# A change to a kernel

A Trainium2 kernel in raw Bass. Each change is traced through the code before it is run; then its result is given, and at the end why.

## The inputs

The reference program's inputs, by name, type and shape:

~~~text
x: float32 [128, 128, 64]
adj: float32 [128, 128, 128]
nodemask: float32 [128, 128]
L0_gnn_W1: float32 [128, 192]
L0_gnn_b1: float32 [192]
L0_gnn_W2: float32 [192, 64]
L0_gnn_b2: float32 [64]
L1_gnn_W0: float32 [64, 128]
L1_gnn_b0: float32 [128]
L1_gnn_W1: float32 [128, 128]
L1_gnn_b1: float32 [128]
L1_gnn_W2: float32 [128, 128]
L1_gnn_b2: float32 [128]
L1_gnn_Wout: float32 [128, 64]
L1_gnn_bout: float32 [64]
L2_gnn_weight: float32 [64, 64]
L2_gnn_bias: float32 [64]
L2_gnn_gamma: float32 [64]
L2_gnn_beta: float32 [64]
L3_gnn_t: float32 []
L3_gnn_W1: float32 [128, 64]
L3_gnn_b1: float32 [64]
L3_gnn_W2: float32 [64, 64]
L3_gnn_b2: float32 [64]
L3_gnn_E1: float32 [128, 64]
L3_gnn_be1: float32 [64]
L3_gnn_E2: float32 [64, 1]
L3_gnn_be2: float32 [1]
~~~

## The kernel

This version passes the check below. Parts that the changes do not touch are left out, as marked.

~~~python
import concourse.bass as bass
from concourse import mybir
from contextlib import ExitStack
F32 = mybir.dt.float32
F16 = mybir.dt.float16
I32 = mybir.dt.int32
ALU = mybir.AluOpType
ACT = mybir.ActivationFunctionType
AX = mybir.AxisListType
def gnn_stack_kernel(nc, a, out):
    B, N, F = a["x"].shape
    H = a["L0_gnn_W2"].shape[0]
    D1 = a["L1_gnn_W0"].shape[1]
    GS = 4
    NG = B // GS
# ... lines 16 to 19 left out
    SS = 5
    MAXR = -(-N // SC)
    MINC = 2
    NC = MAXR - MINC - 1
    MAXC = MAXR
    DIV, SH = 13108, 16
    RING = 4
    EPS = 1e-5
    KEY = 257.0
    XC = 512
    NXC = B * F // XC
    GX = XC // F
    ctx = ExitStack()
    with ctx:
        def sb(name, shape, dt=F32):
            return ctx.enter_context(nc.sbuf_tensor(name, shape, dt))
        def sem(name):
            return ctx.enter_context(nc.semaphore(name))
        x = sb("x_all", [N, B * F])
# ... lines 39 to 44 stand in the diff
        key_i = sb("key_i", [N, MAXC + 1], I32)
        slot_key = sb("slot_key", [N, MAXC + 1])
        before16 = sb("before16", [N, N], F16)
        row_i = sb("row_i", [N, N], I32)
        row16 = sb("row16", [N, N], F16)
        row_slots = sb("row_slots", [1, N], F16)
        cand_i = sb("cand_i", [N, NC], I32)
        cand = sb("cand", [N, NC])
        eps_col = sb("eps_col", [N, 1])
        w1a = sb("w1a", [F, H])
        w1b = sb("w1b", [F, H])
        wac = sb("wac", [F + 1, 2 * H])
        wmax = sb("wmax", [N, 1])
        wmax_all = sb("wmax_all", [N, 1])
        wexp = sb("wexp", [N, 1])
        wscale = sb("wscale", [N, 1])
        unscale = sb("unscale", [N, 1])
        w2a = sb("w2a", [N, F])
        w2b = sb("w2b", [H - N + 1, F])
# ... lines 64 to 76 left out
        nm_in = sb("nm_in", [B, N])
        nm = sb("nm", [N, B])
        rcnt = sb("rcnt", [N, 1])
        cnt_col = sb("cnt_col", [N, 1])
        bn6 = sb("bn6", [N, B, 6])
        var = sb("var", [N, B])
        dif = sb("dif", [N, B])
        msum = sb("msum", [N, B])
        std = sb("std", [N, B])
        rstd = sb("rstd", [N, B])
        nmr = sb("nmr", [N, B])
        adj_in = sb("adj_in", [N, 2, GS * N])
        sgn = sb("sgn", [N, GS * N], F16)
        mask = sb("mask", [N, 2, GS * N], F16)
        CH = SC * N
        work = sb("work", [N, 2 * (B * F + 4 * XC)], F16)
        y = work[:, 0:2 * B * F].bitcast(F32)
        tmp = work[:, 2 * B * F:].bitcast(F32).rearrange("p (a c) -> p a c", c=XC)
        places = [0]
        def place(size):
            places[0] += size
            assert places[0] <= 2 * (B * F + 4 * XC)
# ... lines 99 to 104 left out
        host = sb("host", [N, 2, GS * N], F16)
        past = sb("past", [N, GS * N], F16)
        ranks2 = sb("ranks2", [N, GS * N], F16)
        degp = sb("degp", [N, GS])
        over = sb("over", [N, GS, NC])
        over_i = sb("over_i", [N, GS, NC], I32)
        rows_i = sb("rows_i", [N, GS, NC], I32)
        rows_or = sb("rows_or", [N, GS, NC], F16)
        nfull = sb("nfull", [N, GS])
        own = sb("own", [N, GS])
        left = sb("left", [N, GS])
        left_i = sb("left_i", [N, GS], I32)
        pieces_i = sb("pieces_i", [N, GS], I32)
        pieces = sb("pieces", [N, GS], F16)
        pad = sb("pad", [N, GS])
        start = sb("start", [N, GS])
        end = sb("end", [N, GS])
        shift = sb("shift", [N, GS])
        chunks = sb("chunks", [1, B], I32)
# ... lines 124 to 130 stand in the diff
        acc2 = sb("acc2", [N, 4 * H])
        hm = sb("hm", [N, 2, H])
        hm2 = sb("hm2", [N, 2, H])
        hmTa = sb("hmTa", [N, 2, N])
        hmTb = sb("hmTb", [H - N + 1, 2, GS * N])
        hn = sb("hn", [N, 2, (GS + 1) * F])
        hT = hT0
        msg = adj_in
        hid = acc[:, 0:2, 0:GS * N]
        upd = acc[:, 2:4, 0:GS * F]
        ss = sb("ss", [N, B])
        stat = acc2[:, 0:6 * F].rearrange("p (k f) -> p k f", f=F)
        bank = [ctx.enter_context(nc.psum_tensor(f"bank{n}", [N, 512], F32)) for n in range(8)]
        adj_v = a["adj"].rearrange("b i j -> i b j")
        x_v = a["x"].rearrange("b n f -> n b f")
        out_v = out.rearrange("b n f -> n b f")
        x3 = x[:, :].rearrange("p (b f) -> p b f", f=F)
        ds = bass.ds
        s_w0 = sem("layer0_weights_loaded")
# ... lines 150 to 168 left out
        def spread(ap, n):
            return ap.unsqueeze(0).broadcast_to([N, n])
        loads0 = [
            (w1a[:, :], a["L0_gnn_W1"][0:F, :]), (w1b[:, :], a["L0_gnn_W1"][F:2 * F, :]),
            (wac[F:F + 1, 0:H], row(a["L0_gnn_b1"], H)),
            (w2a[:, :], a["L0_gnn_W2"][0:N, :]), (w2b[0:H - N, :], a["L0_gnn_W2"][N:H, :]),
            (w2b[H - N:H - N + 1, :], row(a["L0_gnn_b2"], F)),
# ... lines 176 to 196 left out
        def layernorm_scales(dve, n):
# ... lines 198 to 200 left out
            v.tensor_tensor(dif[:, :], m0, m1, ALU.subtract)
# ... lines 202 to 206 left out
            v.tensor_tensor(var[:, :], var[:, :], dif[:, :], ALU.add).then_inc(s_var64, 1)
            dve.wait_ge(s_std, n)
            v.reciprocal(rstd[:, :], std[:, :]).then_inc(s_rstd, 1)
            dve.wait_ge(s_rstd, n)
            v.scalar_tensor_tensor(out=nmr[:, :], in0=msum[:, :], scalar=-0.5, in1=rstd[:, :],
                                   op0=ALU.mult, op1=ALU.mult).then_inc(s_ln, 1)
        def stats(b):
            return nc.vector.bn_stats(bn6[:, ds(b, 1), :].rearrange("p a t -> p (a t)"), x[:, ds(b * F, F)])
        with nc.Block() as block:
            @block.sync
            def _(sp):
                load_adj(sp, 0, 0)
                for n in range(4):
                    sp.dma_start(x3[:, 32 * n:32 * n + 32, :], x_v[:, 32 * n:32 * n + 32, :]).then_inc(s_x[n], 16)
                load_adj(sp, 1, 1)
                for dst, src in loads:
                    sp.dma_start(dst, src).then_inc(s_w, 16)
            @block.gpsimd
            def _(pool):
# ... lines 226 to 237 stand in the diff
                                base=0, pattern=[[1, N]], channel_multiplier=-1).then_inc(s_pstep, 1)
                pool.wait_ge(s_pstep, 2)
                g.affine_select(out=rankw[:, :], in_=rankw[:, :], compare_op=ALU.not_equal, fill=KEY,
                                base=0, pattern=[[-1, N]], channel_multiplier=1)
                g.memset(ones16[:, :], 1.0)
                g.memset(ones[:, :], 1.0)
                g.memset(eps_col[:, :], EPS)
                g.memset(hn[:, :, 0:F], 0.0)
                g.iota(row_i[:, :], pattern=[[1, N]], base=0, channel_multiplier=0)
                g.iota(cand_i[:, :], pattern=[[1, NC]], base=MINC, channel_multiplier=0)
                g.iota(key_i[:, :], pattern=[[SC, MAXC + 1]], base=int(KEY), channel_multiplier=0)\
                 .then_inc(s_const, 1)
                pool.wait_ge(s_wmax, 1)
                g.partition_all_reduce(wmax_all[:, :], wmax[:, :], N, bass.bass_isa.ReduceOp.max)\
                 .then_inc(s_wall, 1)
            @block.scalar
            def _(act):
                for dst, src in loads0:
# ... lines 256 to 259 left out
            def _(pe):
                pe.wait_ge(s_const, 1)
                pe.wait_ge(s_w0, ALL_W0)
                nc.tensor.transpose(bank[0][:, 0:N], nm_in[:, :], ident[:, :]).then_inc(s_nmT, 1)
                pe.wait_ge(s_nm, 1)
                nc.tensor.matmul(bank[1][:, 0:B], ones[:, :], nm[:, :], start=True, stop=True).then_inc(s_cnt, 1)
            @block.vector
            def _(dve):
# ... lines 268 to 275 left out
                v.memset(wac[F:F + 1, H:2 * H], 0.0)
                def x_stats(n):
                    dve.wait_ge(s_x[n], 16)
                    for b in range(n * B // 4, (n + 1) * B // 4):
# ... lines 280 to 284 left out
                settled(v.tensor_tensor(wac[0:F, 0:H], w1a[:, :], w1b[:, :], ALU.add))
                v.tensor_copy(wac[0:F, H:2 * H], w1b[:, :])
                settled(v.tensor_scalar(wac[:, 0:H], wac[:, 0:H], -1.0, None, ALU.mult))
# ... lines 288 to 291 left out
                v.tensor_copy(nm[:, :], bank[0][:, 0:B]).then_inc(s_nm, 1)
                dve.wait_ge(s_cnt, 1)
                settled(v.tensor_reduce(cnt_col[:, :], bank[1][:, 0:B], AX.X, ALU.add))
# ... lines 295 to 313 left out
        s_mask = sem("mask_made")
        s_rank = sem("ranks_made")
        s_rs = sem("ranks_copied")
        s_deg = sem("degree_row_copied")
        s_dc = sem("degree_columns_made")
        s_rows = sem("rows_per_candidate_made")
        s_sum = sem("rows_per_candidate_summed")
        s_nop = sem("slot_count_step")
        s_n = sem("slot_counts_ready")
        s_st = sem("first_host_rows_made")
        s_first = sem("first_host_rows_copied")
        s_host = sem("host_rows_ready")
        s_rkT = sem("transposed_ranks_made")
        s_rankT = sem("transposed_ranks_copied")
        s_hr = sem("host_ranks_made")
        s_hostT = sem("host_ranks_copied")
        s_rs2 = sem("host_slot_ranks_made")
        s_h = sem("h_normalised")
        s_hTp = sem("h_transposed")
# ... lines 333 to 338 stand in the diff
        s_done = [sem(f"edges_in_bank{k}") for k, *_ in OWN]
        s_free = [sem(f"bank{k}_summed") for k, *_ in OWN]
        s_half = sem("neighbour_sums_paired")
        s_hm = sem("neighbour_sum_ready")
        s_T = sem("sum_transposed")
        s_hmT = sem("sum_transpose_copied")
# ... lines 345 to 351 stand in the diff
        def pe_adj(pe, g, p, use):
            pe.wait_ge(s_adj[p], use * 16 + 16)
            pe.wait_ge(s_hostT, g)
            pe.wait_ge(s_h, g + 1)
            for q in range(GS):
                last = nc.tensor.transpose(pA3[:, q * N:(q + 1) * N], adj_in[:, p, q * N:(q + 1) * N], ident[:, :])
            last.then_inc(s_adjTp, 1)
            for q in range(GS):
                last = nc.tensor.transpose(pH[0:F, q * N:(q + 1) * N], h0[:, q * F:(q + 1) * F], ident[:, :])
            last.then_inc(s_hTp, 1)
        def pe_rank(pe, g, p):
            pe.wait_ge(s_mask, g + 1)
            pe.wait_ge(s_hT, g + 1)
            nc.tensor.matmul(pA3[:, :], rankw[:, :], mask[:, p, :], start=True, stop=True)
            nc.tensor.matmul(pDeg[F:F + 1, :], ones16[:, 0:1], mask[:, p, :], start=True, stop=True)\
              .then_inc(s_rank, 1)
        def pe_degrees(pe, g, p):
            pe.wait_ge(s_mask, g + 1)
            pe.wait_ge(s_host, g)
            for q in range(GS):
                last = nc.tensor.matmul(pSmall[:, q:q + 1], mask[:, p, q * N:(q + 1) * N], ones16[:, 0:1],
                                        start=True, stop=True)
            last.then_inc(s_dc, 1)
        def pe_sum_rows(pe, g):
            pe.wait_ge(s_rows, g + 1)
            nc.tensor.matmul(pSmall, ones16[:, :], rows_or[:, :, :].rearrange("p q c -> p (q c)"),
                             start=True, stop=True).then_inc(s_sum, 1)
        def pe_first_rows(pe, g):
            pe.wait_ge(s_n, g + 1)
            nc.tensor.matmul(pSmall[:, 0:GS], before16[:, :], pieces[:, :], start=True, stop=True).then_inc(s_st, 1)
        def pe_rank_nodes(pe, g, p):
            pe.wait_ge(s_rs, g + 1)
            for q in range(GS):
                last = nc.tensor.matmul(pA3[:, q * N:(q + 1) * N], mask[:, p, q * N:(q + 1) * N], rankw[:, :],
                                        start=True, stop=True)
            last.then_inc(s_rkT, 1)
        def pe_host_ranks(pe, g, p):
            pe.wait_ge(s_rankT, g + 1)
            pe.wait_ge(s_host, g + 1)
            pe.wait_ge(s_deg, g + 1)
            for q in range(GS):
                cols = slice(q * N, (q + 1) * N)
                nc.tensor.matmul(pA3[:, cols], rankT[:, cols], host[:, p, cols], start=True, stop=False)
                nc.tensor.matmul(pA3[:, cols], ones16[0:1, :], row_slots[:, :], start=False, stop=True)
                last = nc.tensor.matmul(pH[:, cols], host[:, p, cols], ident16[:, :], start=True, stop=True)
# ... lines 397 to 414 stand in the diff
            nc.tensor.matmul(pT[0:H - N, N:2 * N], hm[:, q % 2, N:H], ident[:, :], start=True, stop=False)
            nc.tensor.matmul(pT[0:H - N, N:2 * N], hm2[:, q % 2, N:H], part, start=False, stop=True)\
              .then_inc(s_T, 1)
        def pe_update(pe, b, g, p, q):
            pe.wait_ge(s_hmT, b + 1)
            pe.wait_ge(s_deg, g + 1)
            pe.wait_ge(s_x0, b)
            if known(b) and b == 0:
                pe.wait_ge(s_n, 2)
            nc.tensor.matmul(pU, hmTa[:, q % 2, :], w2a[:, :], start=True, stop=False)
            nc.tensor.matmul(pU, hmTb[:, p, q * N:(q + 1) * N], w2b[:, :], start=False, stop=True).then_inc(s_W2, 1)
        def ring_place(eng, pos, chunk):
            eng.reg_alu(pos, chunk, RING - 1, ALU.bitwise_and)
            eng.reg_mul(pos, pos, CH)
            return eng.snap(pos, min_val=0, max_val=(RING - 1) * CH)
        def pe_chunk(pe, q, banks, node, regs):
            cnt, prev, full_prev, pos = regs
            pe.reg_mov(prev, cnt)
            pe.reg_add(cnt, cnt, 1)
            at = ring_place(pe, pos, prev)
            for k, n_bank, first, slots in banks:
                ps = bank[n_bank]
                pe.wait_ge(s_free[k], full_prev if k == 2 else prev)
                for e, part in enumerate((ac_hi, ac_lo)):
                    nc.tensor.matmul(ps[:, 0:slots * H].rearrange("p (t h) -> p t h", t=slots), node,
                                     part[:, q, 0:H].unsqueeze(1).broadcast_to([N, slots, H]),
# ... lines 441 to 443 left out
                for t in range(slots):
                    hot = onehot[:, ds(at + (first + t) * N, N)]
                    for e, part in enumerate((ac_hi, ac_lo)):
                        last = nc.tensor.matmul(ps[:, t * H:(t + 1) * H], hot, part[:, q, H:2 * H],
                                                start=False, stop=(e == 1 and t == slots - 1))
                last.then_inc(s_done[k], 1)
        def pe_slots(pe, b, g, u, q, regs, between):
            pe.wait_ge(s_lo, b + 1)
# ... lines 452 to 459 left out
        def around(i, body, *more):
            for u in range(2):
                g = 2 * i + u
                for q in range(GS):
                    nxt = None if known(g) and g == NG - 1 else g + 1
# ... lines 465 to 475 left out
        def act_adj(act, g, p):
            act.wait_ge(s_adjTp, g + 1)
            nc.scalar.activation(adjT[:, ds(g * (GS * N), GS * N)], pA3[:, :], ACT.Copy)
            nc.scalar.activation(sgn[:, :], pA3[:, :], ACT.Sign).then_inc(s_sg, 1)
            act.wait_ge(s_sg, g + 1)
            nc.scalar.activation(mask[:, p, :], sgn[:, :], ACT.Relu).then_inc(s_mask, 1)
            act.wait_ge(s_hTp, g + 1)
            nc.scalar.activation(hT0[0:F, p, :], pH[0:F, :], ACT.Copy).then_inc(s_hT, 1)
        def act_h(act, g):
            act.wait_ge(s_hTp, g)
            for q in range(GS):
                last = nc.scalar.activation(h0[:, q * F:(q + 1) * F], x[:, ds((g * GS + q) * F, F)], ACT.Relu,
                                            bias=nmr[:, ds(g * GS + q, 1)], scale=rstd[:, ds(g * GS + q, 1)])
            last.then_inc(s_h, 1)
        def act_rank(act, g, p):
            act.wait_ge(s_rank, g + 1)
            for t in range(SC):
                last = nc.scalar.activation(rs[:, p, :, t, :], pA3[:, :].rearrange("p (q j) -> p q j", q=GS),
                                            ACT.Copy, bias=-float(t))
# ... lines 495 to 497 left out
            act.wait_ge(s_first, g + 1)
            for q in range(GS):
                cols = slice(q * N, (q + 1) * N)
                last = nc.scalar.activation(rankT[:, cols], pA3[:, cols], ACT.Identity, bias=shift[:, q:q + 1])
            last.then_inc(s_rankT, 1)
        def act_host_ranks(act, g, p):
            act.wait_ge(s_hr, g + 1)
            nc.scalar.activation(ranks2[:, :], pA3[:, :], ACT.Copy)
            nc.scalar.activation(hostT[:, p, :], pH[:, :], ACT.Copy).then_inc(s_hostT, 1)
            act.wait_ge(s_hostT, g + 1)
            for t in range(SS):
                last = nc.scalar.activation(rs2[:, p, :, t, :], ranks2[:, :].rearrange("p (q j) -> p q j", q=GS),
                                            ACT.Copy, bias=-float(t))
            last.then_inc(s_rs2, 1)
        def act_degrees(act, g, p, updates):
            act.wait_ge(s_rank, g + 1)
            if updates is not None:
                act.wait_ge(s_W2, updates)
            nc.scalar.activation(hmTb[F:F + 1, p, :], pDeg[F:F + 1, :], ACT.Copy).then_inc(s_deg, 1)
# ... lines 517 to 533 stand in the diff
            nc.scalar.activation(hmTa[:, q % 2, :], pT[:, 0:N], ACT.Copy, scale=unscale[:, 0:1])
            nc.scalar.activation(hmTb[0:H - N, p, q * N:(q + 1) * N], pT[0:H - N, N:2 * N], ACT.Copy,
                                 scale=unscale[0:H - N, 0:1]).then_inc(s_hmT, 1)
        def dve_rows(dve, g):
            v = nc.vector
            dve.wait_ge(s_dc, g + 1)
            v.tensor_scalar(degp[:, :], pSmall[:, 0:GS], float(SS - 1), None, ALU.add).then_inc(s_nop, 1)
            dve.wait_ge(s_nop, 12 * g + 1)
            v.tensor_tensor(over[:, :, :], degp[:, :].unsqueeze(2).broadcast_to([N, GS, NC]),
                            cand[:, :].unsqueeze(1).broadcast_to([N, GS, NC]), ALU.subtract).then_inc(s_nop, 1)
            dve.wait_ge(s_nop, 12 * g + 2)
            v.tensor_scalar(over_i[:, :, :], over[:, :, :], float(SS - 1), float(DIV), ALU.max, ALU.mult)\
             .then_inc(s_nop, 1)
            dve.wait_ge(s_nop, 12 * g + 3)
            v.tensor_scalar(rows_i[:, :, :], over_i[:, :, :], SH, None, ALU.arith_shift_right).then_inc(s_nop, 1)
            dve.wait_ge(s_nop, 12 * g + 4)
            v.tensor_copy(rows_or[:, :, :], rows_i[:, :, :]).then_inc(s_rows, 1)
        def dve_counts(dve, g, p):
            v = nc.vector
            dve.wait_ge(s_sum, g + 1)
            v.tensor_scalar(over[:, :, :], pSmall.rearrange("p (q c) -> p q c", q=GS), float(N), None, ALU.is_gt)\
# ... lines 555 to 561 left out
            v.tensor_tensor(left[:, :], degp[:, :], own[:, :], ALU.subtract).then_inc(s_nop, 1)
# ... lines 563 to 572 left out
        def dve_first_rows(dve, g, p):
            dve.wait_ge(s_st, g + 1)
            dve.wait_ge(s_host, g)
            nc.vector.tensor_copy(start[:, :], pSmall[:, 0:GS])
            nc.vector.tensor_tensor(end[:, :], pSmall[:, 0:GS], pieces[:, :], ALU.add)
            nc.vector.scalar_tensor_tensor(out=shift[:, :], in0=pSmall[:, 0:GS], scalar=float(SS), in1=own[:, :],
                                           op0=ALU.mult, op1=ALU.subtract).then_inc(s_first, 1)
# ... lines 580 to 586 left out
            nc.vector.tensor_tensor(host[:, p, :], host[:, p, :], past[:, :], ALU.subtract).then_inc(s_host, 1)
# ... lines 588 to 590 left out
        def dve_slots(dve, b, g, u, q, regs, between):
# ... lines 592 to 597 left out
            def own_chunk():
                dve.reg_mov(full_prev, full)
                dve.reg_add(full, full, 1)
                for k, n_bank, _, slots in OWN:
                    sums = acc[:, q, (k % 2) * 2 * H:(k % 2) * 2 * H + slots * H]
# ... lines 603 to 609 left out
                    nc.vector.scalar_tensor_tensor(out=sums, in0=bank[n_bank][:, 0:slots * H], scalar=0.0, in1=sums,
                                                   op0=ALU.min, op1=ALU.add).then_inc(s_free[k], 1)
            def shared_chunk():
                for k, n_bank, _, slots in SHARED:
                    sums = acc2[:, (k % 2) * 2 * H:(k % 2) * 2 * H + slots * H]
                    ps = bank[n_bank][:, 0:slots * H]
# ... lines 616 to 625 left out
            at = count()
            dve.wait_ge(s_rs2, g + 1)
            dve_onehot(rs2[:, u, q, :, :], SS, 0, at)
            own_chunk()
            at = count()
            if not (known(b) and b == B - 1):
                g1, p1, q1 = group_of(b, g, u, q, -1)
                dve.wait_ge(s_rs, g1 + 1)
                dve_onehot(rs[:, p1, q1, :, :], SC, 0, at)
                dve.wait_ge(s_acc0, b + 2)
                dve.wait_ge(s_n, g1 + 1)
                dve.reg_load(count_reg, chunks[0:1, ds(b + 1, 1)])
            between()
            dve.wait_ge(s_hm, b)
            shared_chunk()
        def dve_update(dve, b):
            xb = x[:, ds(b * F, F)]
            dve.wait_ge(s_x0, b)
            dve.wait_ge(s_W2, b + 1)
# ... lines 645 to 654 stand in the diff
            pool.reg_add(total, total, n)
            for k, *_ in SHARED:
                pool.wait_ge(s_free[k], total)
            for t in (acc[:, q, :], acc2[:, :]):
                last = nc.gpsimd.tensor_tensor(t[:, 0:2 * H], t[:, 0:2 * H], t[:, 2 * H:4 * H], ALU.add)
            last.then_inc(s_half, 1)
            pool.wait_ge(s_half, b + 1)
            nc.gpsimd.tensor_tensor(hm[:, q % 2, :], acc[:, q, 0:H], acc[:, q, H:2 * H], ALU.add)
            nc.gpsimd.tensor_tensor(hm2[:, q % 2, :], acc2[:, 0:H], acc2[:, H:2 * H], ALU.add).then_inc(s_hm, 1)
        with nc.Block() as block:
            @block.sync
            def _(sp):
                with sp.Fori(1, NI) as i:
                    for p in range(2):
                        sp.wait_ge(s_adjTp, 2 * i + p - 1)
                        load_adj(sp, 2 * i + p, p)
            @block.tensor
            def _(pe):
                regs = [pe.alloc_register(f"pe_{r}") for r in ("chunk", "chunk_before", "own_before", "ring_place")]
                pe.reg_mov(regs[0], 0)
                pe.reg_mov(regs[2], 0)
                pe_adj(pe, 0, 0, 0)
                pe_rank(pe, 0, 0)
# ... lines 678 to 684 stand in the diff
                def step(b, g, u, q, nxt, p, use):
                    if nxt is not None:
                        if q == 0:
                            pe_adj(pe, nxt, p, use)
                        if q == 3:
                            pe_rank_nodes(pe, nxt, p)
# ... lines 691 to 696 stand in the diff
                            pe_update(pe, b - 2, *group_of(b, g, u, q, 2))
                        if nxt is not None:
                            if q == 0:
                                pe_rank(pe, nxt, p)
                                pe_degrees(pe, nxt, p)
                            if q == 1:
                                pe_sum_rows(pe, nxt)
                            if q == 2:
                                pe_first_rows(pe, nxt)
                            if q == 3:
                                pe_host_ranks(pe, nxt, p)
                    pe_slots(pe, b, g, u, q, regs, between)
                all_iterations(pe, step)
                pe_transpose_sum(pe, B - 1, NG - 1, 1, 3)
                pe_update(pe, B - 2, NG - 1, 1, 2)
                pe_update(pe, B - 1, NG - 1, 1, 3)
            @block.scalar
            def _(act):
                act_h(act, 0)
                act_adj(act, 0, 0)
                act_h(act, 1)
# ... lines 718 to 724 stand in the diff
                def step(b, g, u, q, nxt, p, use):
                    if nxt is not None:
                        if q == 0:
                            act_adj(act, nxt, p)
                        if q == 1:
                            act_rank(act, nxt, p)
                        if q == 2:
                            act_degrees(act, nxt, p, None if known(nxt) and nxt < 2 else GS * nxt - GS)
                    if not (known(b) and b + 2 >= B):
                        act_ac(act, b + 2, (q + 2) % GS)
                    if not (known(b) and b + 1 >= B):
                        act_init(act, b + 1, *group_of(b, g, u, q, -1))
                    if q == 1 and not (known(g) and g + 2 >= NG):
# ... lines 738 to 743 stand in the diff
                        act_host_ranks(act, nxt, p)
                all_iterations(act, step)
                act_sum(act, B - 1, 1, 3)
            @block.vector
            def _(dve):
                regs = [dve.alloc_register(f"dve_{r}")
                        for r in ("chunk", "chunk_before", "own", "own_before", "ring_place", "slot_chunks")]
                dve.reg_mov(regs[0], 0)
                dve.reg_mov(regs[2], 0)
                dve_rows(dve, 0)
                dve_counts(dve, 0, 0)
                dve_first_rows(dve, 0, 0)
                dve.wait_ge(s_rs, 1)
                dve_onehot(rs[:, 0, 0, :, :], SC, 0, 0)
                dve.wait_ge(s_acc0, 1)
                dve.wait_ge(s_n, 1)
                dve.reg_load(regs[5], chunks[0:1, 0:1])
                def step(b, g, u, q, nxt, p, use):
                    def between():
                        if nxt is not None:
                            if q == 0:
                                dve_rows(dve, nxt)
                            if q == 1:
                                dve_counts(dve, nxt, p)
                            if q == 2:
                                dve_first_rows(dve, nxt, p)
                        if not (known(b) and b < 2):
                            dve_update(dve, b - 2)
                    dve_slots(dve, b, g, u, q, regs, between)
                all_iterations(dve, step)
                for b in range(B - 2, B):
                    dve_update(dve, b)
                dve.wait_ge(s_x0, B)
                stats(B - 1).then_inc(s_bn0, 1)
            @block.gpsimd
# ... lines 779 to 789 stand in the diff
        s_p1 = [sem(f"l1_stage_done{u}") for u in range(2)]
        s_c1 = [sem(f"l1_stage_copied{u}") for u in range(2)]
        s_t1 = [sem(f"l1_update_step{u}") for u in range(2)]
        s_bn1 = sem("layer2_stats_made")
        ST = 7
        s_one = sem("l1_ones_set")
        h1 = work[:, 0:4 * GS * (F + 1)].bitcast(F32).rearrange("p (u q f) -> p u q f", u=2, q=GS)
        aggT = work[0:F + 1, 4 * GS * (F + 1):4 * GS * (F + 1) + 4 * GS * N].bitcast(F32)\
            .rearrange("p (u j) -> p u j", u=2)
        def norm_h1(u, b, q):
            ins = nc.scalar.activation(h1[:, u, q, 0:F], x[:, ds((b + q) * F, F)], ACT.Relu,
                                       bias=nmr[:, ds(b + q, 1)], scale=rstd[:, ds(b + q, 1)])
            if q == GS - 1:
                ins.then_inc(s_hn1[u], 1)
        def l1_bank(u, st):
            return bank[4 * u + (2 if st == ST - 1 else st % 2)]
        def norm_graph(s_done, u, b, q, last):
            ins = nc.scalar.activation(hn[:, u, (q + 1) * F:(q + 2) * F], x[:, ds((b + q) * F, F)], ACT.Relu,
                                       bias=nmr[:, ds(b + q, 1)], scale=rstd[:, ds(b + q, 1)])
# ... lines 809 to 812 left out
        with nc.Block() as block:
# ... lines 814 to 847 left out
            def _(act):
# ... lines 849 to 853 left out
                def group_pair(i, more):
                    for st in range(ST):
                        for u in range(2):
# ... lines 857 to 859 left out
                            if st == 0:
                                nc.scalar.activation(aggT[:, u, :], ps[0:F + 1, :], ACT.Copy).then_inc(s_c1[u], 1)
                            elif st in (1, 3, 5):
                                nc.scalar.activation(hid[:, u, :], ps[:, :], ACT.Relu).then_inc(s_c1[u], 1)
# ... lines 864 to 873 left out
            def _(dve):
# ... lines 875 to 881 left out
                def group_pair(i, before):
                    for st in (2, 4):
                        for u in range(2):
                            dve.wait_ge(s_p1[u], ST * i + st + 1)
                            bias = l1b1 if st == 2 else l1b2
                            nc.vector.tensor_tensor(
                                msg[:, u, :].rearrange("p (q d) -> p q d", q=GS),
                                l1_bank(u, st)[:, :].rearrange("p (q d) -> p q d", q=GS),
                                bias[:, :].unsqueeze(1).broadcast_to([N, GS, D1]), ALU.add).then_inc(s_c1[u], 1)
# ... lines 891 to 898 left out
                    for u in range(2):
                        dve.wait_ge(s_p1[u], ST * i + ST)
                        nc.vector.tensor_tensor(up3[u], l1_bank(u, ST - 1)[:, 0:GS * F].rearrange("p (q f) -> p q f", q=GS),
                                                l1bo[:, :].unsqueeze(1).broadcast_to([N, GS, F]), ALU.add)\
                          .then_inc(s_c1[u], 1)
                    for u in range(2):
                        dve.wait_ge(s_c1[u], ST * i + ST)
                        nc.vector.tensor_tensor(up3[u], up3[u],
                                                nm[:, ds(GS * grp(u, i), GS)].unsqueeze(2).broadcast_to([N, GS, F]),
# ... lines 908 to 923 left out
        with nc.Block() as block:
            @block.tensor
            def _(pe):
                with pe.Fori(0, NI) as i:
                    for st in range(2):
                        for u in range(2):
                            ps = bank[4 * u + st]
# ... lines 931 to 935 left out
                            for q in range(GS):
                                cols = slice(q * N, (q + 1) * N)
                                if st == 0:
# ... lines 939 to 941 left out
                                    last = nc.tensor.matmul(ps[0:F, cols], hq, ident[:, :], start=False, stop=True)
# ... lines 943 to 947 left out
            def _(act):
# ... lines 949 to 953 left out
                def group_pair(i, more):
# ... lines 955 to 959 left out
                    for u in range(2):
                        b0 = GS * grp(u, i)
                        act.wait_ge(s_p2[u], 2 * i + 2)
                        nc.scalar.activation(y[:, ds(b0 * F, GS * F)], bank[4 * u + 1][:, 0:GS * F], ACT.Copy)
                        act.wait_ge(s_n2[u], i)
                        nc.scalar.activation(upd[:, u, :], bank[4 * u + 1][:, 0:GS * F], ACT.Square)\
# ... lines 966 to 970 left out
            def _(dve):
                dve.wait_ge(s_bn1, NI)
                layernorm_scales(dve, 3)
                with dve.Fori(0, NI) as i:
                    for u in range(2):
                        dve.wait_ge(s_p2[u], 2 * i + 1)
                        nc.vector.tensor_copy(hT[0:F, u, :], bank[4 * u][0:F, :]).then_inc(s_c2[u], 1)
# ... lines 978 to 1007 left out
        def per_graph(t, c):
            return t[:, ds(c * GX, GX)].unsqueeze(2).broadcast_to([N, GX, F])
        def per_feature(t):
            return t.unsqueeze(1).broadcast_to([N, GX, F])
# ... lines 1012 to 1015 left out
        def centre(eng, ops, k):
            with eng.Fori(0, NXC // 2) as n:
                c = 2 * n + k
                ops.tensor_tensor(g3(yc(c)), g3(yc(c)), per_feature(stat[:, 1, :]), ALU.subtract).then_inc(s_d[k], 1)
        with nc.Block() as block:
            @block.tensor
            def _(pe):
                for c in range(NXC):
                    pe.wait_ge(s_y[c % 2], c // 2 + 1)
                    last = nc.tensor.matmul(bank[0][0:GX, :], nm[:, c * GX:(c + 1) * GX], y[:, c * XC:(c + 1) * XC],
# ... lines 1026 to 1028 left out
                nc.tensor.matmul(bank[1][:, :], ones[0:GX, :], blk, start=True, stop=True).then_inc(s_tot, 1)
                for c in range(NXC):
                    pe.wait_ge(s_dq, c + 1)
                    nc.tensor.matmul(bank[2][0:GX, :], nm[:, c * GX:(c + 1) * GX], tmp[:, 2 + c % 2, :],
                                     start=(c == 0), stop=(c == NXC - 1)).then_inc(s_dms, 1)
                pe.wait_ge(s_blk, 2)
                nc.tensor.matmul(bank[3][:, :], ones[0:GX, :], blk, start=True, stop=True).then_inc(s_tot, 1)
            @block.vector
            def _(dve):
# ... lines 1038 to 1049 left out
                v.tensor_tensor(blk, bank[0][0:GX, :], block_mask, ALU.mult).then_inc(s_blk, 1)
                dve.wait_ge(s_tot, 1)
                settled(v.tensor_reduce(stat[:, 0, :], bank[1][:, :].rearrange("p (g f) -> p f g", f=F), AX.X, ALU.add))
# ... lines 1053 to 1056 left out
                v.tensor_tensor(blk, bank[2][0:GX, :], block_mask, ALU.mult).then_inc(s_blk, 1)
                dve.wait_ge(s_tot, 2)
                settled(v.tensor_reduce(stat[:, 2, :], bank[3][:, :].rearrange("p (g f) -> p f g", f=F), AX.X, ALU.add))
# ... lines 1060 to 1084 left out
            def _(act):
# ... lines 1086 to 1093 left out
                for c in range(NXC):
                    act.wait_ge(s_yb, c + 1)
                    for b in range(c * GX, (c + 1) * GX):
                        yb = y[:, b * F:(b + 1) * F]
                        last = act.activation(yb, yb, ACT.Relu, scale=nm[:, b:b + 1])
# ... lines 1099 to 1101 left out
            def _(pool):
# ... lines 1103 to 1105 left out
                g.affine_select(out=block_mask, in_=block_mask, compare_op=ALU.is_ge, fill=0.0,
                                base=0, pattern=[[1, XC]], channel_multiplier=-F).then_inc(s_cutmask, 1)
                pool.wait_ge(s_cutmask, 2)
                g.affine_select(out=block_mask, in_=block_mask, compare_op=ALU.is_ge, fill=0.0,
                                base=F - 1, pattern=[[-1, XC]], channel_multiplier=F).then_inc(s_cutmask, 1)
# ... lines 1111 to 1129 left out
        with nc.Block() as block:
            @block.tensor
            def _(pe):
                with pe.Fori(0, NI) as i:
                    for st in range(3):
                        for u in range(2):
                            ps = bank[4 * u + st]
# ... lines 1137 to 1139 left out
                            if st == 0:
                                pe.wait_ge(s_hn3[u], i + 1)
                                for q in range(GS):
# ... lines 1143 to 1146 left out
                                    last = nc.tensor.transpose(ps[0:F, cols], hq, ident[:, :])
# ... lines 1148 to 1156 left out
            def _(act):
# ... lines 1158 to 1162 left out
                def group_pair(i, more):
                    for u in range(2):
                        act.wait_ge(s_p3[u], 3 * i + 2)
                        nc.scalar.activation(hT[0:F, u, :], bank[4 * u + 1][0:F, :], ACT.Tanh, bias=l3b1[:, 0:1])\
# ... lines 1167 to 1174 left out
            def _(dve):
                with dve.Fori(0, NI) as i:
                    for u in range(2):
                        dve.wait_ge(s_p3[u], 3 * i + 1)
                        nc.vector.tensor_copy(msg[:, u, :], bank[4 * u][:, :]).then_inc(s_c3[u], 1)
                    for u in range(2):
                        dve.wait_ge(s_p3[u], 3 * i + 3)
                        dve.wait_ge(s_out[u], 16 * i)
                        nc.vector.tensor_tensor(upd[:, u, :], bank[4 * u + 2][:, 0:GS * F],
# ... lines 1184 to 1214 left out
~~~

## The check

Each version is built for the chip and then run in the instruction-level simulator with its race detector on. The run must end, and the outputs must be finite and agree with the reference within bounds. A version can fail by a data race, a semaphore race, a deadlock, NaN or inf, wrong values, a read of memory that it has not written, or a refusal by the build. The simulator fills memory that was never written with NaN and refuses most reads of bytes that still belong to an earlier tile. The race detector takes semaphore waits and drains, with what follows from them, as order. Queue order serves between TensorE's matmuls and transposes, except in the row-tile case below; on another engine it does not order a compute instruction's write after an earlier compute instruction's read, whatever the distance. It also counts as data races, when nothing orders them, two engines on one PSUM bank and 32-partition quadrant, reads included; two matmuls from different row tiles of one tiling mode into one bank and quadrant; and two Pool instructions in which different Q7 cores both read or both write the same 16 partitions, the cores being counted from each operand's start partition. A wait on an engine's compute instruction covers its earlier compute instructions. Most reads of SBUF or PSUM bytes last written under another tensor's name are refused, padding included.

## Change 1, to the kernel above

~~~diff
--- before.py
+++ after.py
@@ -39,6 +39,7 @@
         adjT = sb("adjT_all", [N, B * N])
         ident = sb("ident", [N, N])
         ident16 = sb("ident16", [N, N], F16)
+        minus16 = sb("minus16", [N, N], F16)
         rankw = sb("rankw", [N, N], F16)
         ones16 = sb("ones16", [N, N], F16)
         ones = sb("ones", [N, N])
@@ -124,7 +125,7 @@
         neg_pad = sb("neg_pad", [N, 2, GS])
         h0 = sb("h0", [N, GS * F])
         hT0 = sb("hT0", [F + 1, 2, GS * N])
-        ac32 = sb("ac32", [N, 2, 2 * H])
+        a32 = sb("a32", [N, 2, H])
         ac_hi = sb("ac_hi", [N, 4, 2 * H], F16)
         ac_lo = sb("ac_lo", [N, 4, 2 * H], F16)
         acc = sb("acc", [N, 4, 4 * H])
@@ -226,12 +227,15 @@
                 g = nc.gpsimd
                 g.memset(ident[:, :], 0.0)
                 g.memset(ident16[:, :], 0.0)
+                g.memset(minus16[:, :], 0.0)
                 g.memset(before16[:, :], 1.0)
                 g.memset(rankw[:, :], 1.0).then_inc(s_pstep, 1)
                 pool.wait_ge(s_pstep, 1)
                 for m in (ident, ident16):
                     g.affine_select(out=m[:, :], in_=m[:, :], compare_op=ALU.not_equal, fill=1.0,
                                     base=0, pattern=[[-1, N]], channel_multiplier=1)
+                g.affine_select(out=minus16[:, :], in_=minus16[:, :], compare_op=ALU.not_equal, fill=-1.0,
+                                base=0, pattern=[[-1, N]], channel_multiplier=1)
                 g.affine_select(out=before16[:, :], in_=before16[:, :], compare_op=ALU.is_gt, fill=0.0,
                                 base=0, pattern=[[1, N]], channel_multiplier=-1)
                 g.affine_select(out=rankw[:, :], in_=rankw[:, :], compare_op=ALU.is_ge, fill=0.0,
@@ -333,6 +337,7 @@
         s_hT = sem("h_transpose_copied")
         s_AC = sem("AC_product_made")
         s_hi = sem("AC_high_part_made")
+        s_rest = sem("AC_less_high_part_made")
         s_lo = sem("AC_low_part_made")
         s_acc0 = sem("sum_initialised")
         s_G = sem("onehot_chunk_made")
@@ -345,7 +350,8 @@
         s_W2 = sem("layer0_update_made")
         s_x0 = sem("x_updated_layer0")
         s_bn0 = sem("layer1_stats_made")
-        pT, pU, pSmall = bank[2][:, 0:2 * N], bank[7][:, 0:F], bank[7][:, F:F + GS * NC]
+        pT, pU, pSmall = bank[7][:, 2 * N:4 * N], bank[7][:, 0:F], bank[7][:, F:F + GS * NC]
+        assert F + GS * NC <= 2 * N
         pA3, pDeg, pH, pAC = bank[3], bank[4], bank[4], bank[2]
         def known(v):
             return isinstance(v, int)
@@ -397,18 +403,18 @@
             last.then_inc(s_hr, 1)
         def pe_ac(pe, b, g, p, q):
             pe.wait_ge(s_hT, g + 1)
-            pe.wait_ge(s_hi, b)
-            if not (known(b) and b < 4):
-                pe.wait_ge(s_hmT, b - 3)
+            pe.wait_ge(s_lo, b)
             nc.tensor.matmul(pAC[:, 0:2 * H], hT0[:, p, q * N:(q + 1) * N], wac[:, :], start=True, stop=True)\
               .then_inc(s_AC, 1)
+        def pe_rest(pe, b, q):
+            pe.wait_ge(s_hi, b + 1)
+            nc.tensor.matmul(pAC[:, 0:2 * H], minus16[:, :], ac_hi[:, q, :], start=False, stop=True,
+                             skip_group_check=True)\
+              .then_inc(s_rest, 1)
         def pe_transpose_sum(pe, b, g, p, q):
             pe.wait_ge(s_hm, b + 1)
             pe.wait_ge(s_hostT, g + 1)
-            if not (known(b) and b + 4 > B):
-                pe.wait_ge(s_hi, b + 4)
-            else:
-                pe.wait_ge(s_hmT, b)
+            pe.wait_ge(s_hmT, b)
             part = hostT[:, p, q * N:(q + 1) * N]
             nc.tensor.matmul(pT[:, 0:N], hm[:, q % 2, 0:N], ident[:, :], start=True, stop=False)
             nc.tensor.matmul(pT[:, 0:N], hm2[:, q % 2, 0:N], part, start=False, stop=True)
@@ -517,17 +523,19 @@
         def act_ac(act, b, q):
             act.wait_ge(s_AC, b + 1)
             if not (known(b) and b < 2):
-                act.wait_ge(s_lo, b - 1)
                 act.wait_ge(s_acc0, b - 1)
-            nc.scalar.activation(ac32[:, q % 2, :], pAC[:, 0:2 * H], ACT.Copy)
-            nc.scalar.activation(ac_hi[:, q, :], pAC[:, 0:2 * H], ACT.Copy).then_inc(s_hi, 1)
+            nc.scalar.activation(ac_hi[:, q, :], pAC[:, 0:2 * H], ACT.Copy)
+            nc.scalar.activation(a32[:, q % 2, :], pAC[:, 0:H], ACT.Copy).then_inc(s_hi, 1)
+        def act_low(act, b, q):
+            act.wait_ge(s_rest, b + 1)
+            nc.scalar.activation(ac_lo[:, q, :], pAC[:, 0:2 * H], ACT.Copy).then_inc(s_lo, 1)
         def act_init(act, b, g, p, q):
             act.wait_ge(s_n, g + 1)
             act.wait_ge(s_hi, b + 1)
             if not (known(b) and b < 4):
                 act.wait_ge(s_hm, b - 3)
             nc.scalar.activation(acc[:, q, :].rearrange("p (t h) -> p t h", t=4),
-                                 ac32[:, q % 2, 0:H].unsqueeze(1).broadcast_to([N, 4, H]), ACT.Relu,
+                                 a32[:, q % 2, :].unsqueeze(1).broadcast_to([N, 4, H]), ACT.Relu,
                                  scale=neg_pad[:, p, q:q + 1]).then_inc(s_acc0, 1)
         def act_sum(act, b, p, q):
             act.wait_ge(s_T, b + 1)
@@ -645,10 +653,6 @@
             nc.vector.tensor_tensor(xb, pU, xb, ALU.add).then_inc(s_x0, 1)
             if not (known(b) and b == 0):
                 stats(b - 1)
-        def pool_low(pool, b, q):
-            pool.wait_ge(s_hi, b + 1)
-            nc.gpsimd.tensor_tensor(ac_lo[:, q, :], ac32[:, q % 2, :], ac_hi[:, q, :], ALU.subtract)\
-              .then_inc(s_lo, 1)
         def pool_sum(pool, b, g, q, total):
             pool.wait_ge(s_n, g + 1)
             n = pool.value_load(chunks[0:1, ds(b, 1)], min_val=MINC + 1, max_val=MAXC)
@@ -678,7 +682,9 @@
                 pe_degrees(pe, 0, 0)
                 pe_ac(pe, 0, 0, 0, 0)
                 pe_sum_rows(pe, 0)
+                pe_rest(pe, 0, 0)
                 pe_ac(pe, 1, 0, 0, 1)
+                pe_rest(pe, 1, 1)
                 pe_first_rows(pe, 0)
                 pe_rank_nodes(pe, 0, 0)
                 pe_host_ranks(pe, 0, 0)
@@ -691,6 +697,8 @@
                     if not (known(b) and b + 2 >= B):
                         pe_ac(pe, b + 2, *group_of(b, g, u, q, -2))
                     def between():
+                        if not (known(b) and b + 2 >= B):
+                            pe_rest(pe, b + 2, (q + 2) % GS)
                         if not (known(b) and b < 1):
                             pe_transpose_sum(pe, b - 1, *group_of(b, g, u, q, 1))
                         if not (known(b) and b < 2):
@@ -718,7 +726,9 @@
                 act_rank(act, 0, 0)
                 act_degrees(act, 0, 0, None)
                 act_ac(act, 0, 0)
+                act_low(act, 0, 0)
                 act_ac(act, 1, 1)
+                act_low(act, 1, 1)
                 act_init(act, 0, 0, 0, 0)
                 act_rank_nodes(act, 0)
                 act_host_ranks(act, 0, 0)
@@ -738,6 +748,8 @@
                         act_h(act, g + 2)
                     if nxt is not None and q == 3:
                         act_rank_nodes(act, nxt)
+                    if not (known(b) and b + 2 >= B):
+                        act_low(act, b + 2, (q + 2) % GS)
                     if not (known(b) and b < 1):
                         act_sum(act, b - 1, *group_of(b, g, u, q, 1)[1:])
                     if nxt is not None and q == 3:
@@ -779,11 +791,7 @@
             def _(pool):
                 total = pool.alloc_register("pool_chunks")
                 pool.reg_mov(total, 0)
-                pool_low(pool, 0, 0)
-                pool_low(pool, 1, 1)
                 def step(b, g, u, q, nxt, p, use):
-                    if not (known(b) and b + 2 >= B):
-                        pool_low(pool, b + 2, (q + 2) % GS)
                     pool_sum(pool, b, g, q, total)
                 all_iterations(pool, step)
         s_hn1 = [sem(f"l1_h_normalised{u}") for u in range(2)]
~~~

### Trace

1. Hunks in order.
 - SBUF adds `minus16` [N,N] fp16; `ac32` [N,2,2H] becomes `a32` [N,2,H].
 - Pool memsets `minus16` to 0, then `affine_select` puts -1 on its diagonal.
 - New semaphore `s_rest`.
 - `pT` moves from `bank[2][:, 0:2N]` to `bank[7][:, 2N:4N]`; an assert keeps `pU` and `pSmall` below column 2N.
 - `pe_ac` waits `s_lo >= b` and drops its `s_hi` and `s_hmT` waits. New `pe_rest` adds -ac_hi into `pAC`. `pe_transpose_sum` now waits `s_hmT >= b` always.
 - `act_ac` writes `ac_hi` and `a32`; new `act_low` copies `pAC` to `ac_lo`; `act_init` reads `a32`.
 - `pool_low` goes. Calls of `pe_rest` and `act_low` appear in the preludes and steps.

2. Sizes. `GS * N` columns fill `pA3[:, :]`, which is 512 wide, so with GS = 4, N = 128. `minus16` costs 256 bytes per partition; `ac32` to `a32` saves 16H - 8H = 8H bytes, and H exceeds N because `w2b` has H-N+1 rows, so SBUF use falls. `pT` spans columns 256 to 511 of bank 7, within the bank.

3. `minus16`. Is it written before it is read? The memset sits before `s_pstep` 1, on which Pool waits before the select. `s_const` is incremented later on Pool, and the first block ends before `pe_rest` runs. Both matmul operands, `minus16` and `ac_hi`, are fp16 SBUF tensors; the output is fp32 PSUM. Legal.

4. Does `pe_rest` add to the right data? `pe_ac` uses `start=True` on bank 2, setting its columns' bits. `pe_rest` with `start=False` therefore accumulates, provided no other start hits bank 2 in between. `pT` has left bank 2, and the printed users `pA3`, `pDeg`, `pH`, `pU` and `pSmall` are banks 3, 4 and 7. In the prelude only `pe_sum_rows(0)` (bank 7) lies between the two. The chunk banks in OWN and SHARED are in left-out lines. The result is AC - ac_hi, as the Pool subtraction gave, subject to fp32 rounding.

5. Bank 2 between PE and ACT. `pe_rest(b)` waits `s_hi >= b+1`, incremented by `act_ac`'s second read, which covers the first. `pe_ac(b)` waits `s_lo >= b`, after `act_low(b-1)`. `act_low(b)` waits `s_rest >= b+1`. All three handovers are ordered.

6. Buffer reuse. `act_ac(b)` overwrites `a32[:, q%2]`, read by `act_init(b-2)`: the wait `s_acc0 >= b-1` covers it. It overwrites `ac_hi[:, q]` of graph b-4: `s_AC >= b+1` comes from a PE matmul issued after the slots of b-4, and MATMULs complete in program order. `ac_lo[:, q]` is protected likewise by `s_rest`. `pool_low`'s removed wait `s_hi` guarded only its own reads.

7. Can the new waits lock? Prelude: PE `pe_ac(0)`, then `pe_sum_rows(0)` waits on DVE `s_rows` 1, which follows `pe_degrees(0)`; then `pe_rest(0)` waits `s_hi` 1. ACT reaches `act_ac(0)` after `act_degrees`, whose `s_rank` is already issued. `act_low(0)` gives `s_lo` 1, then `pe_ac(1)` proceeds. In step b=3 (q=3) ACT does `act_ac(5)`, `act_init(4)`, `act_rank_nodes(1)`, `act_low(5)`. PE issued `pe_rank_nodes` first in that step, and `s_first` 2 came from DVE at b=2, so `act_rank_nodes` passes. PE `pe_rest(5)` needs `s_hi` 6 from `act_ac(5)`. No cycle appears in the printed lines. Last: for b = B-2 and B-1 both sides skip the new calls.

8. Bank 7. Users are now: PE writes of `pT`, `pU`, `pSmall`; ACT reads of `pT` in `act_sum`; DVE reads of `pU` and `pSmall`. All cover 128 partitions except the `pT[0:H-N]` half. The Trainium skill's PSUM page says two engines on one bank and quadrant collide whatever columns they touch, so the column assert does not separate them. Ordering must come from semaphores.

9. Step b=1, q=1, on PE: `between()` runs `pe_rest(3)`, then `pe_transpose_sum(0)`, whose last matmul increments `s_T` to 1. `pe_update` is skipped since b < 2. Then q == 1 issues `pe_sum_rows(1)`, waiting only `s_rows >= 2`. Its matmul writes `pSmall` in bank 7. Meanwhile ACT `act_sum(0)` waits `s_T >= 1` and reads `pT[:, 0:N]` in bank 7, signalling with `s_hmT` 1. Does any PE wait between `s_T` and the `pSmall` matmul imply `s_hmT >= 1`? `s_rows` 2 is from `dve_rows(1)` in the `between()` of step 0, which depends on `s_dc` and DVE steps, never on `act_sum(0)`. Nothing orders the ACT read before the PE write, and the ACT read cannot be forced after it either, since its wait is only `s_T` 1.

10. Is the same hole present in steady state? At step b=6, PE runs `pe_transpose_sum(5)` (`s_T` 6), then `pe_update(4)`: waits `s_hmT >= 5`, `s_deg >= 2`, `s_x0 >= 4`. `s_hmT` 5 is `act_sum(4)`. `act_sum(5)` gives 6 and is not waited for. So PE writes `pU` in bank 7 while ACT may read `pT` for graph 5. Formerly `pT` sat in bank 2, so that overlap was between different banks.

11. DVE against ACT in the same step: `dve_update(4)` waits `s_x0 >= 4` and `s_W2 >= 5`, then reads `pU`. Neither wait follows `act_sum(5)`, which waits only `s_T` 6. Two readers on one bank and quadrant collide too.

12. In the other direction, `pe_transpose_sum(0)` against the DVE reads in `dve_rows(1)`: `s_hm >= 1` follows Pool's wait on SHARED `s_free`, which DVE raises in `shared_chunk()` after `between()` at b=0. That DVE read is covered. The tail repeats the hole: `pe_transpose_sum(B-1)` is followed by `pe_update(B-2)`, which waits `s_hmT >= B-1` and not B.

13. Weighing. The bank 2 arithmetic, buffer reuse and wait graph hold. The move of `pT` into bank 7 leaves ACT's reads of it unordered with PE writes and DVE reads of the same bank in nearly every step, first met around b=1. No left-out line can add a wait inside these printed functions. The forecast is a PSUM bank conflict, reported as a data race.

Verdict before the run: it fails with a data race (chance of passing: 3 in 100).

### Result

The version failed with a data race.

~~~text
PsumBankConflict: PSUM bank conflict (core 0): Activation READ(bank7) and the earlier PE WRITE(bank7) both use PSUM bank 7, partitions 0-31, and nothing orders them: the earlier instruction is PE instruction #165 and engine Activation is only synchronized with PE instructions through #164.
Prior Instruction I-693 :  PE Matmult wait:S[rows_per_candidate_made]>=2 out=[dt.float32@bank7_set+64:[[512, 128], [1, 64]]] in=[dt.float16@rows_or_set:[[64, 128], [1, 64]], dt.float16@ones16_set:[[128, 128], [1, 128]]] start_tensor_calc=True stop_tensor_calc=True tile_size=(128, 128) tile_position=(0, 0)  update:S[rows_per_candidate_summed]++1
Current Instruction I-4790 : ACT Activation wait:S[sum_transposed]>=1 out=[dt.float32@hmTa_set:[[256, 128], [1, 128]]] in=[dt.float32@bank7_set+256:[[512, 128], [1, 128]], 0, dt.float32@unscale_set:[[1, 128], [1, 1]], 0] func=ActivationFunctionType.Copy 
~~~

## Trying a fix

Step 9 found it: `act_sum(0)`, I-4790 at `s_T` 1, reads bank 7 while I-693, PE #165 of `pe_sum_rows(1)`, writes `pSmall`. Steps 10 and 11 find the same slip at `pU`. `pT` returns to bank 2, handed over by `s_lo` and `s_hmT`.

~~~diff
--- before.py
+++ after.py
@@ -351,6 +351,5 @@
         s_x0 = sem("x_updated_layer0")
         s_bn0 = sem("layer1_stats_made")
-        pT, pU, pSmall = bank[7][:, 2 * N:4 * N], bank[7][:, 0:F], bank[7][:, F:F + GS * NC]
-        assert F + GS * NC <= 2 * N
+        pT, pU, pSmall = bank[2][:, 0:2 * N], bank[7][:, 0:F], bank[7][:, F:F + GS * NC]
         pA3, pDeg, pH, pAC = bank[3], bank[4], bank[4], bank[2]
         def known(v):
@@ -405,4 +404,6 @@
             pe.wait_ge(s_hT, g + 1)
             pe.wait_ge(s_lo, b)
+            if not (known(b) and b < 4):
+                pe.wait_ge(s_hmT, b - 3)
             nc.tensor.matmul(pAC[:, 0:2 * H], hT0[:, p, q * N:(q + 1) * N], wac[:, :], start=True, stop=True)\
               .then_inc(s_AC, 1)
@@ -415,5 +416,8 @@
             pe.wait_ge(s_hm, b + 1)
             pe.wait_ge(s_hostT, g + 1)
-            pe.wait_ge(s_hmT, b)
+            if not (known(b) and b + 4 > B):
+                pe.wait_ge(s_lo, b + 4)
+            else:
+                pe.wait_ge(s_hmT, b)
             part = hostT[:, p, q * N:(q + 1) * N]
             nc.tensor.matmul(pT[:, 0:N], hm[:, q % 2, 0:N], ident[:, :], start=True, stop=False)
~~~

PE writes `pT` of graph b only after `act_low(b + 3)`, and `pe_ac(b + 4)` waits for `act_sum(b)`. No `start=True` into bank 2 by printed lines falls between `pe_ac` and `pe_rest`. The new risk is a deadlock, but `pe_rest(b + 3)` precedes the transpose on PE and `act_low(b + 3)` precedes `act_sum(b)` on ACT. Left-out loop lines and a fault hidden behind the first remain small risks. Chance of passing: 90 in 100.

The patched version passed the check.

The run confirms the patch as a whole, not each edit alone; it was not run on a chip. It cures the fault and gives up the `pT` move and its overlap: the transpose again waits for ACT's reads of `pAC`. The low part stays off Pool. The forecast's "only after `act_low(b + 3)`" is false for the last three graphs, where `pe_transpose_sum` waits `s_hmT >= b`. No other printed place needs mending.

## Why change 1 failed

The rule is the one on the Trainium skill's PSUM page: accesses by two engines are kept apart by bank and 32-partition quadrant, not by column. Before the change `pT` shared bank 2 with `pAC`, under `pe.wait_ge(s_hmT, b - 3)` in `pe_ac` and `pe.wait_ge(s_hi, b + 4)` in `pe_transpose_sum`. A chip would be exposed too: that page has an overlapping TensorE write and ScalarE read raise `PSUM_COLLISION` and spoil read data.

The trace in hindsight. Step 9 decided it, and the message names the pair that it found. Steps 10 and 11 and the tail in step 12 follow from the code, but no run showed them; the patched version has none of them, since `pT` is in bank 2. Step 12's covered read rests partly on left-out lines of `shared_chunk`, and step 4 leaves the OWN and SHARED banks open. The pass of the patched version bears out the bank 2 accumulation of step 4 and the absence of deadlock in step 7, both under the added waits and not for the failing version's own order.

To carry over. When a PSUM region moves into another bank, list every engine that touches any column of that bank and check that waits order every two accesses by different engines that share a 32-partition quadrant of it, two reads included; an assert on disjoint columns proves nothing about a bank conflict.
